# Final FFN result and output store of the block part moved from x[1] to tok[0], with the x_out and F[1]["out"] waits rearranged

A Trainium2 kernel in raw Bass, reviewed for correctness before it was run.

## The reference

~~~python
import numpy as np
import jax
import jax.numpy as jnp
def _softmax(x, axis=-1):
    return jax.nn.softmax(x, axis=axis)
def _gelu(x):
    return jax.nn.gelu(x, approximate=True)
def _silu(x):
    return jax.nn.silu(x)
def _sigmoid(x):
    return jax.nn.sigmoid(x)
def _layernorm(x, axis=-1, eps=1e-05):
    m = jnp.mean(x, axis=axis, keepdims=True)
    v = jnp.var(x, axis=axis, keepdims=True)
    return (x - m) / jnp.sqrt(v + eps)
def _scatter_add(tgt, idx, src, axis=0):
    return tgt.at[idx].add(src)
def _segment_sum(src, seg, n):
    return jax.ops.segment_sum(src, seg, n)
kernel_name = 'mk_hybrid_d1_jaxref_r4_552907'
def setup_inputs(seed: int=0):
    np.random.seed(seed)
    _w = jnp.asarray
    def _L0_attn_a_setup():
        import jax, jax.numpy as jnp
        import numpy as np
        B, L, D = (2, 512, 256)
        H = 16
        DH = D // H
        FACTOR = 0.6
        U = max(1, min(L, int(FACTOR * L)))
        def _split_heads(x):
            b, l, d = x.shape
            return x.reshape(b, l, H, DH).transpose(0, 2, 1, 3)
        key = jax.random.key(seed)
        ks = jax.random.split(key, 9)
        s = 0.02
        return {'x': jax.random.normal(ks[0], (B, L, D), dtype=jnp.float32), 'Wq': jax.random.normal(ks[1], (D, D), dtype=jnp.float32) * s, 'bq': jnp.zeros((D,), dtype=jnp.float32), 'Wk': jax.random.normal(ks[2], (D, D), dtype=jnp.float32) * s, 'bk': jnp.zeros((D,), dtype=jnp.float32), 'Wv': jax.random.normal(ks[3], (D, D), dtype=jnp.float32) * s, 'bv': jnp.zeros((D,), dtype=jnp.float32), 'Wo': jax.random.normal(ks[4], (D, D), dtype=jnp.float32) * s, 'bo': jnp.zeros((D,), dtype=jnp.float32)}
    _L0_attn_a_in = _L0_attn_a_setup()
    def _L0_attn_b_setup():
        import jax, jax.numpy as jnp
        import numpy as np
        D_MODEL = 256
        N_HEADS = 16
        D_K = D_MODEL // N_HEADS
        D_HID = 4 * D_MODEL
        GATE_TEMP = 16.0
        RMS_EPS = 1e-06
        LN_EPS = 1e-05
        def _rmsnorm(x, scale):
            norm = jnp.sqrt(jnp.sum(x * x, axis=-1, keepdims=True))
            rms = norm / np.sqrt(x.shape[-1]).astype(np.float32)
            return x / (rms + RMS_EPS) * scale
        def _silu(x):
            return x * jax.nn.sigmoid(x)
        def _gla(x, wq, wk, wv, wg1, bg1, wg2, bg2, wog, bog, wo):
            xb = jnp.swapaxes(x, 0, 1)
            B, T, C = xb.shape
            H, dk = (N_HEADS, D_K)
            q = (xb @ wq.T).reshape(B, T, H, dk)
            k = (xb @ wk.T).reshape(B, T, H, dk)
            v = (xb @ wv.T).reshape(B, T, H, dk)
            gate_hidden = _silu(xb @ wg1.T + bg1)
            alpha = jax.nn.sigmoid((gate_hidden @ wg2.T + bg2) / GATE_TEMP).reshape(B, T, H, dk)
            qT, kT, vT, aT = (jnp.moveaxis(a, 1, 0) for a in (q, k, v, alpha))
            S0 = jnp.zeros((B, H, dk, dk), xb.dtype)
            def step(S, qkva):
                q_t, k_t, v_t, a_t = qkva
                S = a_t[..., None] * S + k_t[..., :, None] * v_t[..., None, :]
                o_t = jnp.einsum('bhk,bhkv->bhv', q_t, S)
                return (S, o_t)
            S_final, oT = jax.lax.scan(step, S0, (qT, kT, vT, aT))
            o = jnp.moveaxis(oT, 0, 1)
            mu = jnp.mean(o, axis=-1, keepdims=True)
            var = jnp.mean((o - mu) ** 2, axis=-1, keepdims=True)
            o = (o - mu) / jnp.sqrt(var + LN_EPS)
            o = o.reshape(B, T, H * dk)
            out_gate = _silu(xb @ wog.T + bog)
            out = o * out_gate @ wo.T
            return (jnp.swapaxes(out, 0, 1), S_final)
        def _reference_tuple_inner(x, scale1, scale2, wq, wk, wv, wg1, bg1, wg2, bg2, wog, bog, wo, w_gate, w_up, w_down):
            attn_out, new_cache = _gla(_rmsnorm(x, scale1), wq, wk, wv, wg1, bg1, wg2, bg2, wog, bog, wo)
            x = x + attn_out
            normed = _rmsnorm(x, scale2)
            ffn = _silu(normed @ w_gate.T) * (normed @ w_up.T) @ w_down.T
            x = x + ffn
            return (x, new_cache)
        key = jax.random.key(seed)
        ks = jax.random.split(key, 20)
        s = 0.02
        def w(k, shape):
            return jax.random.normal(k, shape, dtype=jnp.float32) * s
        inp = {'x': jax.random.normal(ks[0], (512, 4, D_MODEL), dtype=jnp.float32), 'scale1': jnp.ones((D_MODEL,), jnp.float32), 'scale2': jnp.ones((D_MODEL,), jnp.float32), 'wq': w(ks[1], (D_MODEL, D_MODEL)), 'wk': w(ks[2], (D_MODEL, D_MODEL)), 'wv': w(ks[3], (D_MODEL, D_MODEL)), 'wg1': w(ks[4], (16, D_MODEL)), 'bg1': jnp.zeros((16,), jnp.float32), 'wg2': w(ks[5], (D_MODEL, 16)), 'bg2': jnp.zeros((D_MODEL,), jnp.float32), 'wog': w(ks[6], (D_MODEL, D_MODEL)), 'bog': jnp.zeros((D_MODEL,), jnp.float32), 'wo': w(ks[7], (D_MODEL, D_MODEL)), 'w_gate': w(ks[8], (D_HID, D_MODEL)), 'w_up': w(ks[9], (D_HID, D_MODEL)), 'w_down': w(ks[10], (D_MODEL, D_HID))}
        return inp
    _L0_attn_b_in = _L0_attn_b_setup()
    def _L0_ffn_setup():
        import jax, jax.numpy as jnp
        import numpy as np
        IN_F, OUT_F, BLOCK, NBLK = (256, 1024, 64, 16)
        TOPK = NBLK // 4
        key = jax.random.key(seed)
        ks = jax.random.split(key, 7)
        s = 1.0 / np.sqrt(IN_F)
        s2 = 1.0 / np.sqrt(OUT_F)
        return {'x': jax.random.normal(ks[0], (4, 1024, IN_F), jnp.float32), 'router_w': jax.random.uniform(ks[1], (NBLK, IN_F), jnp.float32, -s, s), 'router_b': jax.random.uniform(ks[2], (NBLK,), jnp.float32, -s, s), 'w1': jax.random.uniform(ks[3], (OUT_F, IN_F), jnp.float32, -s, s), 'b1': jax.random.uniform(ks[4], (OUT_F,), jnp.float32, -s, s), 'w2': jax.random.uniform(ks[5], (IN_F, OUT_F), jnp.float32, -s2, s2), 'b2': jax.random.uniform(ks[6], (IN_F,), jnp.float32, -s2, s2)}
    _L0_ffn_in = _L0_ffn_setup()
    _d = {'L0_attn_a_x': _L0_attn_a_in['x'], 'L0_attn_a_Wq': _L0_attn_a_in['Wq'], 'L0_attn_a_bq': _L0_attn_a_in['bq'], 'L0_attn_a_Wk': _L0_attn_a_in['Wk'], 'L0_attn_a_bk': _L0_attn_a_in['bk'], 'L0_attn_a_Wv': _L0_attn_a_in['Wv'], 'L0_attn_a_bv': _L0_attn_a_in['bv'], 'L0_attn_a_Wo': _L0_attn_a_in['Wo'], 'L0_attn_a_bo': _L0_attn_a_in['bo'], 'L0_attn_b_scale1': _L0_attn_b_in['scale1'], 'L0_attn_b_scale2': _L0_attn_b_in['scale2'], 'L0_attn_b_wq': _L0_attn_b_in['wq'], 'L0_attn_b_wk': _L0_attn_b_in['wk'], 'L0_attn_b_wv': _L0_attn_b_in['wv'], 'L0_attn_b_wg1': _L0_attn_b_in['wg1'], 'L0_attn_b_bg1': _L0_attn_b_in['bg1'], 'L0_attn_b_wg2': _L0_attn_b_in['wg2'], 'L0_attn_b_bg2': _L0_attn_b_in['bg2'], 'L0_attn_b_wog': _L0_attn_b_in['wog'], 'L0_attn_b_bog': _L0_attn_b_in['bog'], 'L0_attn_b_wo': _L0_attn_b_in['wo'], 'L0_attn_b_w_gate': _L0_attn_b_in['w_gate'], 'L0_attn_b_w_up': _L0_attn_b_in['w_up'], 'L0_attn_b_w_down': _L0_attn_b_in['w_down'], 'L0_ffn_router_w': _L0_ffn_in['router_w'], 'L0_ffn_router_b': _L0_ffn_in['router_b'], 'L0_ffn_w1': _L0_ffn_in['w1'], 'L0_ffn_b1': _L0_ffn_in['b1'], 'L0_ffn_w2': _L0_ffn_in['w2'], 'L0_ffn_b2': _L0_ffn_in['b2']}
    _x0 = _d['L0_attn_a_x']
    _d['L0_attn_a_x'] = jax.random.normal(jax.random.fold_in(jax.random.key(seed), 1), (8, 512, 256), dtype=_x0.dtype)
    del _x0
    return _d
def reference(L0_attn_a_x, L0_attn_a_Wq, L0_attn_a_bq, L0_attn_a_Wk, L0_attn_a_bk, L0_attn_a_Wv, L0_attn_a_bv, L0_attn_a_Wo, L0_attn_a_bo, L0_attn_b_scale1, L0_attn_b_scale2, L0_attn_b_wq, L0_attn_b_wk, L0_attn_b_wv, L0_attn_b_wg1, L0_attn_b_bg1, L0_attn_b_wg2, L0_attn_b_bg2, L0_attn_b_wog, L0_attn_b_bog, L0_attn_b_wo, L0_attn_b_w_gate, L0_attn_b_w_up, L0_attn_b_w_down, L0_ffn_router_w, L0_ffn_router_b, L0_ffn_w1, L0_ffn_b1, L0_ffn_w2, L0_ffn_b2):
    def _L0_attn_a_ref(x, Wq, bq, Wk, bk, Wv, bv, Wo, bo):
        import jax, jax.numpy as jnp
        import numpy as np
        B, L, D = (2, 512, 256)
        H = 16
        DH = D // H
        FACTOR = 0.6
        U = max(1, min(L, int(FACTOR * L)))
        def _split_heads(x):
            b, l, d = x.shape
            return x.reshape(b, l, H, DH).transpose(0, 2, 1, 3)
        b, l, _ = x.shape
        scale = 1.0 / jnp.sqrt(jnp.asarray(DH, dtype=x.dtype))
        q = _split_heads(x @ Wq + bq)
        k = _split_heads(x @ Wk + bk)
        v = _split_heads(x @ Wv + bv)
        scores = jnp.einsum('bhqd,bhkd->bhqk', q, k) * scale
        sparsity = scores.max(axis=-1) - scores.mean(axis=-1)
        _, top_idx = jax.lax.top_k(sparsity, U)
        q_sel = jnp.take_along_axis(q, top_idx[..., None], axis=2)
        scores_sel = jnp.einsum('bhud,bhkd->bhuk', q_sel, k) * scale
        attn = jax.nn.softmax(scores_sel, axis=-1)
        out_sel = jnp.einsum('bhuk,bhkd->bhud', attn, v)
        bi = jnp.arange(b)[:, None, None]
        hi = jnp.arange(H)[None, :, None]
        out = jnp.zeros_like(q).at[bi, hi, top_idx].set(out_sel)
        out = out.transpose(0, 2, 1, 3).reshape(b, l, D)
        return out @ Wo + bo
    def _L0_attn_b_ref(x, scale1, scale2, wq, wk, wv, wg1, bg1, wg2, bg2, wog, bog, wo, w_gate, w_up, w_down):
        import jax, jax.numpy as jnp
        import numpy as np
        D_MODEL = 256
        N_HEADS = 16
        D_K = D_MODEL // N_HEADS
        D_HID = 4 * D_MODEL
        GATE_TEMP = 16.0
        RMS_EPS = 1e-06
        LN_EPS = 1e-05
        def _rmsnorm(x, scale):
            norm = jnp.sqrt(jnp.sum(x * x, axis=-1, keepdims=True))
            rms = norm / np.sqrt(x.shape[-1]).astype(np.float32)
            return x / (rms + RMS_EPS) * scale
        def _silu(x):
            return x * jax.nn.sigmoid(x)
        def _gla(x, wq, wk, wv, wg1, bg1, wg2, bg2, wog, bog, wo):
            xb = jnp.swapaxes(x, 0, 1)
            B, T, C = xb.shape
            H, dk = (N_HEADS, D_K)
            q = (xb @ wq.T).reshape(B, T, H, dk)
            k = (xb @ wk.T).reshape(B, T, H, dk)
            v = (xb @ wv.T).reshape(B, T, H, dk)
            gate_hidden = _silu(xb @ wg1.T + bg1)
            alpha = jax.nn.sigmoid((gate_hidden @ wg2.T + bg2) / GATE_TEMP).reshape(B, T, H, dk)
            qT, kT, vT, aT = (jnp.moveaxis(a, 1, 0) for a in (q, k, v, alpha))
            S0 = jnp.zeros((B, H, dk, dk), xb.dtype)
            def step(S, qkva):
                q_t, k_t, v_t, a_t = qkva
                S = a_t[..., None] * S + k_t[..., :, None] * v_t[..., None, :]
                o_t = jnp.einsum('bhk,bhkv->bhv', q_t, S)
                return (S, o_t)
            S_final, oT = jax.lax.scan(step, S0, (qT, kT, vT, aT))
            o = jnp.moveaxis(oT, 0, 1)
            mu = jnp.mean(o, axis=-1, keepdims=True)
            var = jnp.mean((o - mu) ** 2, axis=-1, keepdims=True)
            o = (o - mu) / jnp.sqrt(var + LN_EPS)
            o = o.reshape(B, T, H * dk)
            out_gate = _silu(xb @ wog.T + bog)
            out = o * out_gate @ wo.T
            return (jnp.swapaxes(out, 0, 1), S_final)
        def _reference_tuple_inner(x, scale1, scale2, wq, wk, wv, wg1, bg1, wg2, bg2, wog, bog, wo, w_gate, w_up, w_down):
            attn_out, new_cache = _gla(_rmsnorm(x, scale1), wq, wk, wv, wg1, bg1, wg2, bg2, wog, bog, wo)
            x = x + attn_out
            normed = _rmsnorm(x, scale2)
            ffn = _silu(normed @ w_gate.T) * (normed @ w_up.T) @ w_down.T
            x = x + ffn
            return (x, new_cache)
        return _reference_tuple_inner(x, scale1, scale2, wq, wk, wv, wg1, bg1, wg2, bg2, wog, bog, wo, w_gate, w_up, w_down)[0]
    def _L0_ffn_ref(x, router_w, router_b, w1, b1, w2, b2):
        import jax, jax.numpy as jnp
        import numpy as np
        IN_F, OUT_F, BLOCK, NBLK = (256, 1024, 64, 16)
        TOPK = NBLK // 4
        x_shape = x.shape
        xf = x.reshape(-1, IN_F)
        n = xf.shape[0]
        prob = jax.nn.softmax(xf @ router_w.T + router_b, axis=-1)
        _, idx = jax.lax.top_k(prob, TOPK)
        mask = jnp.zeros((n, NBLK), bool).at[jnp.arange(n)[:, None], idx].set(True)
        w1b = w1.reshape(NBLK, BLOCK, IN_F)
        b1b = b1.reshape(NBLK, BLOCK)
        h = jnp.einsum('nd,ibd->nib', xf, w1b) + b1b
        h = jnp.where(mask[:, :, None], h, jnp.zeros((), h.dtype))
        h = jax.nn.relu(h)
        w2b = w2.reshape(IN_F, NBLK, BLOCK)
        y = jnp.einsum('nib,dib->nd', jnp.where(mask[:, :, None], h, 0.0), w2b) + b2
        return y.reshape(x_shape)
    x = L0_attn_a_x
    x = x + _L0_attn_a_ref(_layernorm(x, axis=-1), L0_attn_a_Wq, L0_attn_a_bq, L0_attn_a_Wk, L0_attn_a_bk, L0_attn_a_Wv, L0_attn_a_bv, L0_attn_a_Wo, L0_attn_a_bo)
    x = x + _L0_ffn_ref(_layernorm(x, axis=-1), L0_ffn_router_w, L0_ffn_router_b, L0_ffn_w1, L0_ffn_b1, L0_ffn_w2, L0_ffn_b2)
    x = x + _L0_attn_b_ref(_layernorm(x, axis=-1), L0_attn_b_scale1, L0_attn_b_scale2, L0_attn_b_wq, L0_attn_b_wk, L0_attn_b_wv, L0_attn_b_wg1, L0_attn_b_bg1, L0_attn_b_wg2, L0_attn_b_bg2, L0_attn_b_wog, L0_attn_b_bog, L0_attn_b_wo, L0_attn_b_w_gate, L0_attn_b_w_up, L0_attn_b_w_down)
    x = x + _L0_ffn_ref(_layernorm(x, axis=-1), L0_ffn_router_w, L0_ffn_router_b, L0_ffn_w1, L0_ffn_b1, L0_ffn_w2, L0_ffn_b2)
    return x
_drawn_inputs = setup_inputs
def setup_inputs(seed=0):
    import zlib
    import numpy as np
    out = dict(_drawn_inputs(seed))
    spreads = {'L0_attn_a_bq': (0.0, 0.356),
     'L0_attn_a_bk': (0.0, 2.0),
     'L0_attn_a_bv': (0.0, 0.1),
     'L0_attn_a_bo': (0.0, 0.1),
     'L0_attn_b_scale1': (1.0, 0.6),
     'L0_attn_b_scale2': (1.0, 0.6),
     'L0_attn_b_bg1': (0.0, 2.0),
     'L0_attn_b_bg2': (0.0, 2.0),
     'L0_attn_b_bog': (0.0, 0.772)}
    factors = {'L0_attn_a_Wk': 3.14,
     'L0_attn_a_Wv': 6.974,
     'L0_attn_b_wg1': 59.454,
     'L0_attn_b_wg2': 51.196,
     'L0_attn_b_w_gate': 2.972,
     'L0_attn_b_w_up': 2.969,
     'L0_attn_b_w_down': 2.964,
     'L0_ffn_b1': 4.953}
    for name, (base, spread) in spreads.items():
        noise = np.random.default_rng([zlib.crc32(name.encode()), seed]).standard_normal(out[name].shape)
        drawn = base * np.exp(spread * noise) if base else spread * noise
        out[name] = jnp.asarray(drawn.astype(out[name].dtype))
    for name, factor in factors.items():
        out[name] = (out[name] * factor).astype(out[name].dtype)
    return out
~~~

## The kernel before

This version passed the check below.

Parts that the change does not touch are left out, as marked.

~~~python
from contextlib import ExitStack
import concourse.bass as bass
from concourse import mybir
ALU = mybir.AluOpType
ACT = mybir.ActivationFunctionType
AX_X = mybir.AxisListType.X
F32 = mybir.dt.float32
F32R = mybir.dt.float32r
BF16 = mybir.dt.bfloat16
P = 128
B, L, D = 8, 512, 256
H, DH = 16, 16
NC = D // P
NT = L // P
HU = P // DH
NPAIR = HU // 2
NMS = NPAIR * NT
HG = 4
OR = DH + 1
KEEP = max(1, min(L, int(0.6 * L)))
DROP = L - KEEP
ROUNDS = -(-DROP // 8)
PADS = ROUNDS * 8 - DROP
BIG = 3.0e38
GONE = -3.2e38
LN_EPS = 1e-5
QS = 0.25
PASSES = ((0, 0), (0, 1), (1, 0))
VZ_STRIDE = 1160
PT_BUFS = 4
DVE_LINKS = 18
DVE_LINKS_B = 50
TASKS = [["V", "X0", "X1", "Q", "K", "O0", "mean", "mx", "O1"],
         ["V", "Q", "K", "O0", "mean", "mx", "O1"]]
TASKS_FIRST = ["X0", "X1", "Q0", "K0", "mean0", "Q1", "K1", "mean1", "V", "mx"]
AT = {"V": 1, "X0": 3, "X1": 4, "Q": 6, "K": 7, "O0": 8, "mean": 9, "mx": 13, "O1": 15}
SCORES_AT = [1, 1, 2, 1, 1, 2, 1, 1, 2, 1, 1, 2, 0, 0, 0, 0]
# ... lines 38 to 42 left out
def per_batch(kinds):
    return sum(t in kinds for g in (0, 1) for t in TASKS[g])
def constant_wait(eng, const):
    eng.wait_ge(const["ready"], const["count"])
class Link:
    def __init__(self, eng, sem, const):
        self.eng, self.sem, self.const, self.base, self.n = eng, sem, const, 0, 0
    def __call__(self, ins, alone=False):
# ... lines 51 to 62 left out
def attention(nc, ctx, dram, sb, ps, sem, const):
# ... lines 64 to 127 left out
    NPRO = len(TASKS_FIRST)
    NTASK = sum(map(len, TASKS))
# ... lines 130 to 132 left out
    def sp(eng):
        ld = lambda out, in_, s: eng.dma_start(out, in_).then_inc(s, 16)
        ld(x_in[:, :, :], dram["x"][0].rearrange("(t p) c -> p t c", p=P), x_loaded)
        for n, name in enumerate(("Wq", "Wk", "Wo")):
# ... lines 137 to 182 left out
    def pool(eng):
# ... lines 184 to 195 left out
        with eng.Fori(0, B - 1) as b:
            eng.wait_ge(xn_ready, b + 1)
            g.dma_start(x_in[:, :, :], dram["x_tiles"][:, bass.ts(b + 1, NT), :]).then_inc(x_next, 16)
            power(b + 1)
    def dve(eng):
# ... lines 201 to 224 left out
        link(v.tensor_scalar(bq[:, :], bq[:, :], QS, None, ALU.mult))
        v.tensor_scalar(bkL[:, :], bk[:, :], float(L), None, ALU.mult).then_inc(w_ready, 1)
        def layer_norm(i):
            if isinstance(i, int):
# ... lines 229 to 236 left out
            link(last)
            v.tensor_scalar(ve[:, :], mv[:, :, 1], LN_EPS, None, ALU.add).then_inc(var_ready, 1)
        def normalise(i):
            eng.wait_ge(rstd_ready, i + 1)
# ... lines 241 to 312 left out
        def step(b, g, last):
# ... lines 314 to 316 left out
            for m in range(NMS):
# ... lines 318 to 324 left out
                for t in todo:
# ... lines 326 to 330 left out
                    elif t[0] == "X":
                        split_x(int(t[1]), 2 * (b + 1) + int(t[1]))
                    elif t in "QK":
                        low("QK".index(t), u + 2, g)
                    elif t[0] == "O":
                        outputs(b, g, int(t[1]), no)
                    elif t == "mx":
                        maxima(u + 1, no, 1 - g)
# ... lines 339 to 348 left out
        eng.wait_ge(sp_in, 16)
        link(v.tensor_scalar(race[:, PADS:], spars[:, ::-1], -1.0, None, ALU.mult))
        for _ in range(ROUNDS):
            link(v.max(top8[:, :], race[:, :]))
            link(v.match_replace(race[:, :], top8[:, :], race[:, :], GONE))
        v.tensor_scalar(sel[:, :], race[:, PADS:][:, ::-1], GONE, None,
                        ALU.not_equal).then_inc(sel_ready, 1)
        eng.wait_ge(selT_done, 1)
        v.tensor_copy(selT[:, :, :], bank[0][:, :].rearrange("p (t r) -> p t r", t=NT)).then_inc(selT_ready, 1)
        return link
    def act(eng):
        a = nc.scalar
        a.dma_start(bq[:, :], dram["bq"]).then_inc(w_in, 16)
        a.dma_start(bk[:, :], dram["bk"]).then_inc(w_in, 16)
        def x_out(c, no):
            eng.wait_ge(task_done, no + 1)
            a.activation(xT[:, c, :], misc[:, :], ACT.Copy).then_inc(xT_ready, 1)
        def high(which, w, g, no):
            bias = (bq, bk)[which]
            eng.wait_ge(task_done, no + 1)
            if which == 0 and not (isinstance(w, int) and w == 0):
                for j in range(NPAIR):
                    eng.wait_ge(st_in[j], 16 * 12 * w)
# ... lines 372 to 385 left out
        eng.wait_ge(w_ready, 1)
        x_out(0, 0)
        x_out(1, 1)
        for w in range(2):
            high(0, w, w, TASKS_FIRST.index(f"Q{w}"))
            high(1, w, w, TASKS_FIRST.index(f"K{w}"))
            mean_out(w, TASKS_FIRST.index(f"mean{w}"))
        def step(b, g, last):
            u = 2 * b + g
            todo = tasks_of(last, g)
            for m in range(NMS):
                exps(u, m)
                for t in todo:
# ... lines 399 to 401 left out
                    if t[0] == "X":
                        x_out(int(t[1]), no)
                    elif t in "QK":
                        high("QK".index(t), u + 2, g, no)
                    elif t == "mean":
                        mean_out(g, no)
                    elif t[0] == "O":
                        o_out(u, int(t[1]))
        with eng.Fori(0, B - 1) as b:
            step(b, 0, False)
# ... lines 412 to 414 left out
    def pe(eng):
# ... lines 416 to 450 left out
        def scores(n, i, buf):
            j, qt = divmod(i, NT)
            if not (isinstance(n, int) and n == 0):
                eng.wait_ge(max_done, n)
            for e in range(2):
# ... lines 456 to 474 left out
        eng.wait_ge(init_done, 5)
        eng.wait_ge(const["ready"], const["count"])
        eng.wait_ge(w_ready, 1)
        eng.wait_ge(stage_free, 3)
# ... lines 479 to 503 left out
        def step(b, g, last):
# ... lines 505 to 507 left out
            for m in range(NMS):
# ... lines 509 to 515 left out
                if m < NMS - 1:
                    eng.wait_ge(exp_done, NMS * u + m + 1)
                    scores_T(m + 1, g)
                elif not (last and g == 1):
                    eng.wait_ge(exp_done, NMS * u + m + 1)
                    eng.wait_ge(m_in, 64 * (u + 2))
# ... lines 522 to 539 left out
        def task(b, last, g, t):
# ... lines 541 to 562 left out
            elif t[0] == "X":
                if t == "X0":
                    eng.wait_ge(xn_ready, b + 2)
                x_task(int(t[1]))
            elif t in "QK":
                eng.wait_ge(xT_split, 2 * (b + 2))
# ... lines 569 to 575 left out
            else:
                gr = int(t[1])
                eng.wait_ge(oT_ready, 2 * u + gr + 2)
                o_task(gr)
# ... lines 580 to 589 left out
    return locals()
def project(nc, dram, sb, ps, sem, const, A):
    xi = [A["x_in"], sb("x_in2", [P, NT, D], F32)]
    om = [A["xn"], sb("xn2", [P, NT, D], F32)]
    hi = [A["xT_hi"], sb("xT_hi2", [P, NC, L], F32R)]
    lo = [A["xT_lo"], sb("xT_lo2", [P, NC, L], F32R)]
    oa, selT, bo_all, w_o, ident = A["oa"], A["selT"], A["bo_all"], A["w_o"], const["ident"]
    x_in, x_biased = sem("p_x_in"), sem("p_x_biased")
    masked, tr_done, hi_ready, lo_ready = sem("p_masked"), sem("p_tr_done"), sem("p_hi"), sem("p_lo")
    prod_done, x1_ready, x1_out = sem("p_prod"), sem("p_x1_ready"), sem("p_x1_out")
    def sp(eng):
        with eng.Fori(0, B // 2) as i:
            eng.wait_ge(x1_out, 32 * (i + 1))
            for p in range(2):
                eng.dma_start(xi[p][:, :, :], dram["x_tiles"][:, bass.ts(2 * i + p, NT), :]).then_inc(x_in, 16)
            for p in range(2):
                eng.wait_ge(x1_ready, 2 * i + p + 1)
                eng.dma_start(dram["x1_tiles"][:, bass.ts(2 * i + p, NT), :], xi[p][:, :, :]).then_inc(x1_out, 16)
        eng.wait_ge(x1_out, 32 + 16 * B)
    def pool(eng):
        with eng.Fori(0, B // 2) as i:
            for p in range(2):
                eng.wait_ge(x_in, 32 * (i + 1))
                nc.gpsimd.tensor_tensor(xi[p][:, :, :], xi[p][:, :, :],
                                        bo_all[:, :].unsqueeze(1).to_broadcast([P, NT, D]),
                                        ALU.add).then_inc(x_biased, 1)
    def dve(eng):
        v = nc.vector
        v.memset(const["tiny"][:, 0:1], 0.0).then_inc(x1_out, 32)
        with eng.Fori(0, B // 2) as i:
            for p in range(2):
                b = 2 * i + p
                v.tensor_tensor(om[p][:, :, :].rearrange("p t (h d) -> p t h d", h=H),
                                oa[:, bass.ts(b, NT), :].rearrange("p t (h d) -> p t h d", h=H),
                                selT[:, :, bass.ts(b, H)].unsqueeze(3).to_broadcast([P, NT, H, DH]),
                                ALU.mult).then_inc(masked, 1)
            for p in range(2):
# ... lines 627 to 631 left out
            for p in range(2):
# ... lines 633 to 635 left out
                for k in range(2):
                    rows = xi[p][:, 2 * k:2 * k + 2, :]
                    last = v.tensor_tensor(rows, ps[:, 4 + 2 * p + k, :].rearrange("p (t c) -> p t c", t=2),
                                           rows, ALU.add)
                last.then_inc(x1_ready, 1)
    def act(eng):
# ... lines 642 to 669 left out
PB = L // 8
NBLK = L // PB
T8 = B
NE, TOPK = 16, 4
HID = 1024
NM = HID // P
OFF = 2.0 ** 100
UNDER = -103.0
RMS_EPS = 1e-6
GATE_TEMP = 16.0
NOUT = 9
# ... lines 681 to 685 left out
MERGED = ["g.T", "g.m0", "f0.ln", "g.m1", "f0.T", "g.m2", "f0.rt", "f0.lg", "g.m3", "f0.mk", *steps("f0.m", 7),
# ... lines 687 to 689 left out
          "f1.m4", "og", "o.mean", "o.ln", "f1.m5", "f1.m6", "o.T", "o.wo", "o.rms", "f1.m7", "f1.end", "o.x"]
assert [n for n in MERGED if n in STREAM0] == STREAM0 and [n for n in MERGED if n not in STREAM0] == STREAM1
def block_part(nc, dram, sb, ps, sem, const):
    ident, minus_half, plus_half = const["ident"], const["minus_half"], const["plus_half"]
    def two(name, shape):
        return [sb(f"{name}{i}", shape, F32R) for i in range(2)]
# ... lines 696 to 704 left out
    x = [sb(f"x{s}", [P, NT, D], F32) for s in range(2)]
    tok = [sb(f"tok{s}", [P, NT, D], F32) for s in range(2)]
    xT = [two(f"xT_b{s}", [P, NC, L]) for s in range(2)]
    hf = [[sb(f"hf{s}{k}", [P, L], F32) for k in range(2)] for s in range(2)]
# ... lines 709 to 735 left out
    F = [site("ffn0", *ffn_kinds), site("ffn1", *ffn_kinds)]
    Z = site("z", "var", "rstd", "ss", "rn", "ghs", "out", "cv", "og", "ogb", "ogs", *tr_kinds)
    R = site("rec", "kd", "pr", "hs", "w")
    O = site("o", "os", "ot", "var", "rs", "wo", *tr_kinds)
    G = site("g", "dm", "pd", "xy", "ss", "rn", "gate", "silu", "up", "hh", "hl", "dn", "out", *tr_kinds)
    ACC = [0, 4]
    RING = [2, 6]
    x_in, x_out = sem("b_x_in"), sem("b_x_out")
    stage_in = [sem(f"b_stage_in{k}") for k in range(2)]
    stage_hi, stage_lo = sem("b_stage_hi"), sem("b_stage_lo")
    small_in, b_init = sem("b_small_in"), sem("b_init")
    b_cleared = sem("b_cleared")
    dve_link = sem("b_dve_link")
    pieces = []
    for name, ws in (("w1", w1), ("w_gate", w_gate), ("w_up", w_up)):
        for c in range(NC):
            pieces.append((dram[name][c * P:(c + 1) * P, :], HID, [t[:, c, :] for t in ws]))
    for name, ws in (("w2", w2), ("w_down", w_down)):
        for k in range(2):
            rows = dram[name][k * NM // 2 * P:(k + 1) * NM // 2 * P, :].rearrange("(m p) n -> p m n", p=P)
            pieces.append((rows, HID, [t[:, k * NM // 2:(k + 1) * NM // 2, :] for t in ws]))
    for name, ws in (("wq", w_q), ("wk", w_k), ("wv", w_v), ("wog", w_og), ("wo", w_o)):
        pieces.append((dram[name].rearrange("(c p) n -> p c n", p=P), NC * D, [t[:, :, :] for t in ws]))
    for name, ws in (("rw", w_r), ("wg1", w_g1)):
        pieces.append((dram[name].rearrange("(c p) n -> p c n", p=P), NC * NE, [t[:, :, 0:NE] for t in ws]))
    pieces.append((dram["wg2"], D, [t[0:NE, :] for t in w_g2]))
    def staged(n):
        src, cols, ws = pieces[n]
        rows = ws[0].shape[0]
        v = stage[n % 2][0:rows, 0:cols]
        if len(ws[0].shape) == 3:
            v = v.rearrange("p (m n) -> p m n", m=ws[0].shape[1])
        return v
    small = [(b1[:, :], "b1"), (bg2[:, :], "bg2"), (s1[:, :], "s1"), (s2[:, :], "s2"), (rb[:, :], "rb"), (bg1[:, :], "bg1")]
    NSMALL = len(small) + 2
    def sp(eng):
        def ld(out, in_, s):
            eng.dma_start(out, in_).then_inc(s, 16)
        eng.wait_ge(*const["a_done"])
        for n, (src, _, _) in enumerate(pieces):
            if n >= 2:
                eng.wait_ge(stage_lo, n - 1)
            ld(staged(n), src, stage_in[n % 2])
            if n == 1:
                for out, name in small:
                    ld(out, dram[name], small_in)
                ld(b2_all[:, :], dram["b2"].partition_broadcast(P), small_in)
                ld(bog_all[:, :], dram["bog"].partition_broadcast(P), small_in)
        def load(i):
            for e in range(2):
                ld(x[0][e * PB:(e + 1) * PB, :, :], dram["x1_blocks"][e, bass.ts(i, PB), :, :], x_in)
        def store(j):
            eng.wait_ge(F[1]["out"], j + 1)
            for e in range(2):
                ld(dram["out_blocks"][e, bass.ts(j, PB), :, :], x[1][e * PB:(e + 1) * PB, :, :], x_out)
        load(0)
        with eng.Fori(1, NBLK) as i:
            eng.wait_ge(G["xy"], i)
            load(i)
            store(i - 1)
        store(NBLK - 1)
        eng.wait_ge(x_out, 32 * NBLK)
    def pool(eng):
        g = nc.gpsimd
        eng.wait_ge(*const["a_done"])
        g.memset(expand[:, :], OFF).then_inc(b_init, 1)
        g.memset(head_sum[:, :], 1.0).then_inc(b_init, 1)
        n = 2
        hs3 = head_sum[:, :].rearrange("p (h d) -> p h d", h=HU)
        for out, base, pattern, mult in (
                (expand[:, :], 0, [[1, HID]], -HID // NE), (expand[:, :], HID // NE - 1, [[-1, HID]], HID // NE),
                (hs3, 0, [[-DH, HU], [0, DH]], 1), (hs3, DH - 1, [[DH, HU], [0, DH]], -1)):
            eng.wait_ge(b_init, n)
            g.affine_select(out=out, in_=out, compare_op=ALU.is_ge, fill=0.0, base=base, pattern=pattern,
                            channel_multiplier=mult).then_inc(b_init, 1)
            n += 1
        for n, (_, _, ws) in enumerate(pieces):
            eng.wait_ge(stage_hi, n + 1)
            g.tensor_tensor(ws[1], staged(n), ws[0].bitcast(F32), ALU.subtract).then_inc(stage_lo, 1)
        def power(src, dst, half, wait, done, i):
            eng.wait_ge(wait, i + 1)
            g.tensor_tensor(dst, src, half, ALU.pow).then_inc(done, 1)
        def std(s, S, i):
            power(ve[s][:, :], rstd[s][:, :], minus_half[:, 0:NT], S["var"], S["rstd"], i)
        def ffn_ln(i, s):
            std(s, F[s], i)
            eng.wait_ge(F[s]["src"], i + 1)
            g.tensor_tensor(x[s][:, :, :], x[s][:, :, :], b2_all[:, :].unsqueeze(1).to_broadcast([P, NT, D]),
                            ALU.add).then_inc(F[s]["biased"], 1)
        def rec(i, t):
            if t == 1:
                eng.wait_ge(Z["cv"], NOUT * (i + 1))
            for c in range(NC):
                eng.wait_ge(R["pr"], 2 * T8 * i + 2 * (t - 1) + c + 1)
                keys = kT[:, c, 0:PB * t].rearrange("p (s n) -> p s n", s=t)
                decay = aT[:, c, PB * t:PB * (t + 1)].unsqueeze(1).to_broadcast([P, t, PB])
                g.tensor_tensor(keys, keys, decay, ALU.mult).then_inc(R["kd"], 1)
        def out_rms(i):
            power(ve[0][:, :], rstd[0][:, :], plus_half[:, 0:NT], G["ss"], G["rn"], i)
        def hand_over(i):
            if not (isinstance(i, int) and i == 0):
                eng.wait_ge(x_out, 32 * i)
            g.tensor_tensor(x[1][:, :, :], x[0][:, :, :], y[:, :, :], ALU.add).then_inc(G["xy"], 1)
        def low_h(i, s, m, S, done):
            eng.wait_ge(S[done], NM * i + m + 1)
            hi, lo = h[s][m % 2]
            g.tensor_tensor(lo[:, :], hf[s][m % 2][:, :], hi[:, :].bitcast(F32), ALU.subtract).then_inc(S["hl"], 1)
        parts = {"f0.ln": lambda i: ffn_ln(i, 0), "f1.ln": lambda j: ffn_ln(j, 1), "z.ln": lambda i: std(0, Z, i),
                 "z.rms": lambda i: power(ve[0][:, :], rstd[0][:, :], plus_half[:, 0:NT], Z["ss"], Z["rn"], i),
                 "o.rms": out_rms, "o.x": hand_over}
        for t in range(T8 - 1):
            parts[f"rec{t}"] = lambda i, t=t: rec(i, t + 1)
        for m in range(NM):
            parts[f"f0.m{m}"] = lambda i, m=m: low_h(i, 0, m, F[0], "relu")
            parts[f"f1.m{m}"] = lambda j, m=m: low_h(j, 1, m, F[1], "relu")
            parts[f"g.m{m}"] = lambda j, m=m: low_h(j, 1, m, G, "hh")
        run(eng, parts)
    def run(eng, parts, link=None, per=0):
        for name in STREAM0:
            if name in parts:
                parts[name](0)
        with eng.Fori(1, NBLK) as i:
            if link:
                link.enter(i - 1, per)
            for name in MERGED:
                if name in parts:
                    parts[name](i if name in STREAM0 else i - 1)
            if link:
                link.leave(NBLK - 1)
        for name in STREAM1:
            if name in parts:
                parts[name](NBLK - 1)
    def dve(eng):
        v = nc.vector
        link = Link(eng, dve_link, const)
        eng.wait_ge(*const["a_done"])
        for t in (*w_r, *w_g1):
            v.memset(t[:, :, :].bitcast(F32), 0.0)
        for t in (*w_g2, *gT):
            v.memset(t[:, :].bitcast(F32), 0.0)
        for s in range(2):
            v.memset(maskT[s][:, :], 0.0)
            last = v.memset(lg[s][:, :, 0:TOPK], BIG)
        last.then_inc(b_cleared, 1)
        eng.wait_ge(small_in, 16 * NSMALL)
        link(v.tensor_scalar(bg2[:, :], bg2[:, :], 1.0 / GATE_TEMP, None, ALU.mult))
        def layer_norm(i, s, out, S):
            for t in range(NT):
                last = v.bn_stats(stat[s][:, t, :], x[s][:, t, :])
            link(last, alone=True)
            for t in range(NT):
                last = v.bn_aggr(mv[s][:, t, :], stat[s][:, t, :])
            link(last)
            v.tensor_scalar(ve[s][:, :], mv[s][:, :, 1], LN_EPS, None, ALU.add).then_inc(S["var"], 1)
            eng.wait_ge(S["rstd"], i + 1)
            for t in range(NT):
                last = v.tensor_scalar(out[:, t, :], x[s][:, t, :], mv[s][:, t, 0:1], rstd[s][:, t:t + 1],
                                       ALU.subtract, ALU.mult)
            return last
        def rms_norm(i, squares, out, S):
            link(v.tensor_tensor(squares, y[:, :, :], y[:, :, :], ALU.mult))
            v.tensor_reduce(ve[0][:, :], squares, AX_X, ALU.add).then_inc(S["ss"], 1)
            eng.wait_ge(S["rn"], i + 1)
            link(v.tensor_scalar(ve[0][:, :], rstd[0][:, :], float(D) ** -0.5, RMS_EPS, ALU.mult, ALU.add))
            link(v.reciprocal(rinv[:, :], ve[0][:, :]))
            for t in range(NT):
                last = v.tensor_scalar(out[:, t, :], y[:, t, :], rinv[:, t:t + 1], None, ALU.mult)
            last.then_inc(S["src"], 1)
        def low(i, s, S, scale=None):
            for c in range(NC):
                eng.wait_ge(S["hi"], NC * i + c + 1)
                v.scalar_tensor_tensor(xT[s][1][:, c, :], ps[:, RING[s] + c, :],
                                       1.0 if scale is None else scale[:, c:c + 1],
                                       xT[s][0][:, c, :].bitcast(F32), ALU.mult, ALU.subtract).then_inc(S["lo"], 1)
        def add_down(i, s, S):
            eng.wait_ge(S["dm"], NM * (i + 1))
            for k in range(2):
                rows = x[s][:, 2 * k:2 * k + 2, :]
                last = v.tensor_tensor(rows, ps[:, ACC[s] + k, :].rearrange("p (t c) -> p t c", t=2), rows, ALU.add)
            return last
        def ffn_ln(i, s):
            if s == 0:
                eng.wait_ge(x_in, 32 * (i + 1))
            layer_norm(i, s, tok[s], F[s]).then_inc(F[s]["src"], 1)
        def choose(i, s):
            S = F[s]
            eng.wait_ge(S["lg"], i + 1)
            logits = ps[:, RING[s] + 1, 0:NT * NE].rearrange("p (t e) -> p t e", t=NT)
            link(v.tensor_reduce(lmax[s][:, :], logits, AX_X, ALU.max))
            link(v.tensor_tensor(lg[s][:, :, TOPK:], logits, lmax[s][:, :].unsqueeze(2).to_broadcast([P, NT, NE]),
                                 ALU.subtract))
            link(v.tensor_scalar(lg[s][:, :, TOPK:], lg[s][:, :, TOPK:], UNDER, None, ALU.max), alone=True)
            for t in range(NT):
                last = v.max(top8[s][:, t, :], lg[s][:, t, :])
            link(last, alone=True)
            for t in range(NT):
                last = v.match_replace(lg_out[s][:, t, :], top8[s][:, t, :], lg[s][:, t, :], GONE)
            link(last)
            v.tensor_scalar(mask[s][:, :, :], lg_out[s][:, :, TOPK:], GONE, 1.0, ALU.is_equal,
                            ALU.subtract).then_inc(S["mk"], 1)
        def f0_end(i):
            eng.wait_ge(F[0]["biased"], i + 1)
            link(add_down(i, 0, F[0]))
        def g_end(j):
            eng.wait_ge(G["xy"], j + 1)
            link(add_down(j, 1, G))
        def f1_end(j):
            eng.wait_ge(F[1]["biased"], j + 1)
            add_down(j, 1, F[1]).then_inc(F[1]["out"], 1)
        def gate_in(i):
            eng.wait_ge(Z["cv"], NOUT * i + 1)
            g_in = hf[0][0][0:NE, :]
            link(v.tensor_copy(gT[0][0:NE, :], g_in))
            v.tensor_tensor(gT[1][0:NE, :], g_in, gT[0][0:NE, :].bitcast(F32), ALU.subtract).then_inc(Z["ghs"], 1)
        def product(i, s):
            t, c = divmod(s, NC)
            if t:
                eng.wait_ge(R["kd"], 2 * (T8 - 1) * i + s - 1)
            if s >= 2:
                eng.wait_ge(R["hs"], 2 * T8 * i + s - 1)
            v.tensor_tensor(pr[c][:, 0:PB * (t + 1)].rearrange("p (s n) -> p s n", n=PB),
                            kT[:, c, 0:PB * (t + 1)].rearrange("p (s n) -> p s n", n=PB),
                            qT[:, c, PB * t:PB * (t + 1)].unsqueeze(1).to_broadcast([P, t + 1, PB]),
                            ALU.mult).then_inc(R["pr"], 1)
        def rec(i, t):
            if t == 0:
                eng.wait_ge(Z["cv"], NOUT * (i + 1))
                product(i, 0)
            for s in (2 * t, 2 * t + 1):
                if s + 1 < 2 * T8:
                    product(i, s + 1)
                c = s % NC
                eng.wait_ge(R["hs"], 2 * T8 * i + s + 1)
                bank = ps[:, RING[0] + c, 0:PB * (t + 1)]
                out = oT[:, c, PB * t:PB * (t + 1)]
                if t == 0:
                    v.tensor_tensor(out, bank, vT[:, c, 0:PB], ALU.mult).then_inc(R["w"], 1)
                    continue
                v.tensor_tensor(w[:, 0:PB * (t + 1)], bank, vT[:, c, 0:PB * (t + 1)], ALU.mult).then_inc(R["w"], 1)
                eng.wait_ge(R["w"], 2 * T8 * i + s + 1)
                last = v.tensor_reduce(out, w[:, 0:PB * (t + 1)].rearrange("p (s n) -> p n s", n=PB), AX_X, ALU.add)
                if s < 2 * T8 - 1:
                    link(last)
                else:
                    last.then_inc(O["os"], 1)
        def og_out(i):
            eng.wait_ge(O["os"], i + 1)
            for k in range(2):
                eng.wait_ge(Z["og"], 2 * i + k + 1)
                last = v.tensor_tensor(og[:, 2 * k:2 * k + 2, :],
                                       ps[:, ACC[0] + k, :].rearrange("p (t c) -> p t c", t=2),
                                       bog_all[:, :].unsqueeze(1).to_broadcast([P, 2, D]), ALU.add)
            last.then_inc(Z["ogb"], 1)
        tokh = tok[0][:, :, :].rearrange("p t (h d) -> p (t h) d", d=DH)
        def o_mean(i):
            for k in range(2):
                eng.wait_ge(O["ot"], 2 * i + k + 1)
                last = v.tensor_reduce(mu[:, 2 * k * H:2 * (k + 1) * H],
                                       ps[:, ACC[0] + k, :].rearrange("p (g d) -> p g d", d=DH), AX_X, ALU.add)
            link(last)
            link(v.tensor_scalar(mu[:, :], mu[:, :], 1.0 / DH, None, ALU.mult))
            for k in range(2):
                part = slice(2 * k * H, 2 * (k + 1) * H)
                last = v.tensor_tensor(tokh[:, part, :], ps[:, ACC[0] + k, :].rearrange("p (g d) -> p g d", d=DH),
                                       mu[:, part].unsqueeze(2).to_broadcast([P, 2 * H, DH]), ALU.subtract)
            link(last)
        def o_ln(i):
            sqh = sq_rows.rearrange("p t (h d) -> p (t h) d", d=DH)
            link(v.tensor_tensor(sqh, tokh, tokh, ALU.mult))
            link(v.tensor_reduce(var[:, :], sqh, AX_X, ALU.add))
            v.tensor_scalar(var[:, :], var[:, :], 1.0 / DH, LN_EPS, ALU.mult, ALU.add).then_inc(O["var"], 1)
            eng.wait_ge(Z["ogs"], i + 1)
            link(v.tensor_tensor(tok[0][:, :, :], tok[0][:, :, :], og, ALU.mult))
            eng.wait_ge(O["rs"], i + 1)
            link(v.reciprocal(rs[:, :], rs[:, :]))
            link(v.scalar_tensor_tensor(mu[:, :], var[:, :], -0.5, rs[:, :], ALU.mult, ALU.mult))
            link(v.tensor_tensor(mu[:, :], mu[:, :], rs[:, :], ALU.mult))
            link(v.scalar_tensor_tensor(rs[:, :], mu[:, :], 1.5, rs[:, :], ALU.add, ALU.mult))
            v.tensor_tensor(tokh, tokh, rs[:, :].unsqueeze(2).to_broadcast([P, NT * H, DH]),
                            ALU.mult).then_inc(O["src"], 1)
        def o_add(i):
            for k in range(2):
                eng.wait_ge(O["wo"], 2 * i + k + 1)
                rows = y[:, 2 * k:2 * k + 2, :]
                last = v.tensor_tensor(rows, ps[:, ACC[0] + k, :].rearrange("p (t c) -> p t c", t=2), rows, ALU.add)
            link(last)
        def o_rms(i):
            if not (isinstance(i, int) and i == 0):
                eng.wait_ge(F[1]["tr"], NC * i)
            rms_norm(i, sq_rows, tok[1], G)
        def gated(j, m):
            eng.wait_ge(G["silu"], NM * j + m + 1)
# ... lines 1028 to 1034 left out
        parts = {"f0.ln": lambda i: ffn_ln(i, 0), "f0.T": lambda i: low(i, 0, F[0]), "f0.lg": lambda i: choose(i, 0),
                 "f0.end": f0_end, "z.ln": lambda i: link(layer_norm(i, 0, y, Z)),
                 "z.rms": lambda i: rms_norm(i, tok[0][:, :, :], tok[0], Z), "z.T": lambda i: low(i, 0, Z, s1),
                 "z.o0": gate_in, "og": og_out, "o.mean": o_mean, "o.ln": o_ln, "o.T": lambda i: low(i, 0, O),
                 "o.wo": o_add, "o.rms": o_rms, "g.T": lambda j: low(j, 1, G, s2),
# ... lines 1040 to 1048 left out
    def act(eng):
        a = nc.scalar
        eng.wait_ge(*const["a_done"])
        eng.wait_ge(b_cleared, 1)
        for n, (_, _, ws) in enumerate(pieces):
            eng.wait_ge(stage_in[n % 2], 16 * (n // 2 + 1))
            a.activation(ws[0], staged(n), ACT.Copy).then_inc(stage_hi, 1)
        def high(i, s, S, scale=None):
            for c in range(NC):
                eng.wait_ge(S["tr"], NC * i + c + 1)
                out, src = xT[s][0][:, c, :], ps[:, RING[s] + c, :]
                if scale is None:
                    a.activation(out, src, ACT.Copy).then_inc(S["hi"], 1)
                else:
# ... lines 1063 to 1115 left out
    def pe(eng):
        t_ = nc.tensor
        def transposed(i, s, S):
            eng.wait_ge(S["src"], i + 1)
            for c in range(NC):
                for t in range(NT):
                    last = t_.transpose(ps[:, RING[s] + c, t * P:(t + 1) * P], tok[s][:, t, c * P:(c + 1) * P],
                                        ident[:, :])
                last.then_inc(S["tr"], 1)
        def channels(bank, ws, m, s, close=True):
# ... lines 1126 to 1131 left out
            return last
        def rows(ws, done):
            for t in range(NT):
                n = 0
                for c in range(NC):
                    for a, k in PASSES:
                        last = t_.matmul(ps[:, ACC[0] + t // 2, (t % 2) * D:(t % 2 + 1) * D],
                                         xT[0][a][:, c, t * P:(t + 1) * P], ws[k][:, c, :],
                                         start=n == 0, stop=n == NC * len(PASSES) - 1)
# ... lines 1141 to 1143 left out
        def down(i, s, m, ws, S):
            eng.wait_ge(S["hl"], NM * i + m + 1)
            for t in range(NT):
                for n, (a, k) in enumerate(PASSES):
                    last = t_.matmul(ps[:, ACC[s] + t // 2, (t % 2) * D:(t % 2 + 1) * D],
                                     h[s][m % 2][a][:, t * P:(t + 1) * P], ws[k][:, m, :],
                                     start=m == 0 and n == 0 and t % 2 == 0,
# ... lines 1151 to 1155 left out
        def logits(i, s):
            constant_wait(eng, const)
            eng.wait_ge(F[s]["lt"], i + 1)
            for t in range(NT):
# ... lines 1160 to 1195 left out
        def rec(i, t):
            for s in (2 * t, 2 * t + 1):
                c = s % NC
                eng.wait_ge(R["pr"], 2 * T8 * i + s + 1)
                if s >= 2:
                    eng.wait_ge(R["w"], 2 * T8 * i + s - 1)
                t_.matmul(ps[:, RING[0] + c, 0:PB * (t + 1)], head_sum[:, :], pr[c][:, 0:PB * (t + 1)],
                          start=True, stop=True).then_inc(R["hs"], 1)
            if t == T8 - 2:
                rows(w_og, Z["og"])
        def o_back(i):
            eng.wait_ge(O["os"], i + 1)
            eng.wait_ge(Z["ogb"], i + 1)
            for t in range(NT):
                for c in range(NC):
                    at = (t % 2) * D + c * P
                    last = t_.transpose(ps[:, ACC[0] + t // 2, at:at + P], oT[:, c, t * P:(t + 1) * P], ident[:, :])
                if t % 2:
                    last.then_inc(O["ot"], 1)
        def o_wo(i):
            eng.wait_ge(O["lo"], NC * (i + 1))
            rows(w_o, O["wo"])
        def gated(j, m):
            if m == 0:
# ... lines 1220 to 1249 left out
def build(nc, dram):
    ctx = ExitStack()
    with ctx:
        sb = lambda name, shape, dt: ctx.enter_context(nc.sbuf_tensor(name, shape, dt))
        sem = lambda name: ctx.enter_context(nc.semaphore(name))
        ps = ctx.enter_context(nc.psum_tensor("ps", [P, 8, 512], F32))
# ... lines 1256 to 1258 left out
        const_ready = sem("const_ready")
        tiny = sb("tiny", [P, 2], F32)
        const = {"ident": ident, "minus_half": minus_half, "plus_half": plus_half, "ready": const_ready, "count": 5, "tiny": tiny}
        arena = ExitStack()
        sb_a = lambda name, shape, dt: arena.enter_context(nc.sbuf_tensor(name, shape, dt))
        with arena:
            A = attention(nc, ctx, dram, sb_a, ps, sem, const)
            A2 = project(nc, dram, sb_a, ps, sem, const, A)
        const["a_done"] = (A2["x1_out"], 32 + 16 * B)
        second = lambda name, shape, dt: ctx.enter_context(nc.sbuf_tensor(name, shape, dt))
        BB = block_part(nc, dram, second, ps, sem, const)
# ... lines 1270 to 1276 left out
        def _(eng):
            nc.gpsimd.memset(ident[:, :], 0.0).then_inc(const_ready, 1)
            nc.gpsimd.memset(minus_half[:, :], -0.5).then_inc(const_ready, 1)
            nc.gpsimd.memset(plus_half[:, :], 0.5).then_inc(const_ready, 1)
            nc.gpsimd.memset(tiny[:, :], 0.0).then_inc(const_ready, 1)
            eng.wait_ge(const_ready, 4)
            nc.gpsimd.affine_select(out=ident[:, :], in_=ident[:, :], compare_op=ALU.not_equal, fill=1.0,
# ... lines 1284 to 1288 left out
        def _(eng):
            eng.wait_ge(const_ready, const["count"])
            A["dve"](eng)
            eng.wait_ge(A["selT_ready"], 1)
# ... lines 1293 to 1304 left out
_NAMES = {"x": "L0_attn_a_x", "Wq": "L0_attn_a_Wq", "Wk": "L0_attn_a_Wk", "Wv": "L0_attn_a_Wv", "Wo": "L0_attn_a_Wo",
# ... lines 1306 to 1311 left out
_TRANSPOSED = ("w1", "w2", "rw", "wq", "wk", "wv", "wog", "wo", "wg1", "wg2", "w_gate", "w_up", "w_down")
_COLUMNS = ("bq", "bk", "b1", "bg2", "s1", "s2")
_ONE_COLUMN = ("rb", "bg1")
def kernel(**inputs):
# ... lines 1316 to 1321 left out
    for key, name in _NAMES.items():
# ... lines 1323 to 1331 left out
        dram[key] = nc.dram_tensor(f"in_{key}_dram", a.shape, _mybir.dt.from_np(a.dtype), kind="ExternalInput").ap()
    out = nc.dram_tensor("out_dram", (B, L, D), F32, kind="ExternalOutput").ap()
    x1 = nc.dram_tensor("x1_dram", (B, L, D), F32).ap()
    dram["spars"] = nc.dram_tensor("spars_dram", (B * H, L), F32).ap()
    dram["x_tiles"] = dram["x"].rearrange("b (t p) c -> p (b t) c", p=P)
    dram["x1_tiles"] = x1.rearrange("b (t p) c -> p (b t) c", p=P)
    dram["x1_blocks"] = x1.rearrange("(t e) l c -> e l t c", e=2)
    dram["out_blocks"] = out.rearrange("(t e) l c -> e l t c", e=2)
    build(nc, dram)
    r = _run(nc, [arrays], core_ids=[0])
    return r.results[0]["out_dram"]
~~~

## The change

The last residual add of stream 1 now writes its result to `tok[0]`, and the output DMA reads from there. `x[1]` is then free as soon as that add has run, so the Pool `hand_over` waits only for the DVE add and no longer for the store to reach DRAM. The store's completion is instead awaited at the next trip's `f0.ln`, the first writer of `tok[0]`. `x_out` starts at 32 so that the waits have the same form on every trip.

~~~diff
--- before.py
+++ after.py
@@ -786,16 +786,16 @@
                 ld(x[0][e * PB:(e + 1) * PB, :, :], dram["x1_blocks"][e, bass.ts(i, PB), :, :], x_in)
         def store(j):
             eng.wait_ge(F[1]["out"], j + 1)
             for e in range(2):
-                ld(dram["out_blocks"][e, bass.ts(j, PB), :, :], x[1][e * PB:(e + 1) * PB, :, :], x_out)
+                ld(dram["out_blocks"][e, bass.ts(j, PB), :, :], tok[0][e * PB:(e + 1) * PB, :, :], x_out)
         load(0)
         with eng.Fori(1, NBLK) as i:
             eng.wait_ge(G["xy"], i)
             load(i)
             store(i - 1)
         store(NBLK - 1)
-        eng.wait_ge(x_out, 32 * NBLK)
+        eng.wait_ge(x_out, 32 * (NBLK + 1))
     def pool(eng):
         g = nc.gpsimd
         eng.wait_ge(*const["a_done"])
         g.memset(expand[:, :], OFF).then_inc(b_init, 1)
@@ -833,9 +833,9 @@
         def out_rms(i):
             power(ve[0][:, :], rstd[0][:, :], plus_half[:, 0:NT], G["ss"], G["rn"], i)
         def hand_over(i):
             if not (isinstance(i, int) and i == 0):
-                eng.wait_ge(x_out, 32 * i)
+                eng.wait_ge(F[1]["out"], i)
             g.tensor_tensor(x[1][:, :, :], x[0][:, :, :], y[:, :, :], ALU.add).then_inc(G["xy"], 1)
         def low_h(i, s, m, S, done):
             eng.wait_ge(S[done], NM * i + m + 1)
             hi, lo = h[s][m % 2]
@@ -876,8 +876,9 @@
         for s in range(2):
             v.memset(maskT[s][:, :], 0.0)
             last = v.memset(lg[s][:, :, 0:TOPK], BIG)
         last.then_inc(b_cleared, 1)
+        v.memset(const["tiny"][:, 0:1], 0.0).then_inc(x_out, 32)
         eng.wait_ge(small_in, 16 * NSMALL)
         link(v.tensor_scalar(bg2[:, :], bg2[:, :], 1.0 / GATE_TEMP, None, ALU.mult))
         def layer_norm(i, s, out, S):
             for t in range(NT):
@@ -906,17 +907,21 @@
                 eng.wait_ge(S["hi"], NC * i + c + 1)
                 v.scalar_tensor_tensor(xT[s][1][:, c, :], ps[:, RING[s] + c, :],
                                        1.0 if scale is None else scale[:, c:c + 1],
                                        xT[s][0][:, c, :].bitcast(F32), ALU.mult, ALU.subtract).then_inc(S["lo"], 1)
-        def add_down(i, s, S):
+        def add_down(i, s, S, out=None):
+            out = out or x[s]
             eng.wait_ge(S["dm"], NM * (i + 1))
             for k in range(2):
                 rows = x[s][:, 2 * k:2 * k + 2, :]
-                last = v.tensor_tensor(rows, ps[:, ACC[s] + k, :].rearrange("p (t c) -> p t c", t=2), rows, ALU.add)
+                last = v.tensor_tensor(out[:, 2 * k:2 * k + 2, :],
+                                       ps[:, ACC[s] + k, :].rearrange("p (t c) -> p t c", t=2), rows, ALU.add)
             return last
         def ffn_ln(i, s):
             if s == 0:
                 eng.wait_ge(x_in, 32 * (i + 1))
+                if not isinstance(i, int):
+                    eng.wait_ge(x_out, 32 * i)
             layer_norm(i, s, tok[s], F[s]).then_inc(F[s]["src"], 1)
         def choose(i, s):
             S = F[s]
             eng.wait_ge(S["lg"], i + 1)
@@ -940,9 +945,11 @@
             eng.wait_ge(G["xy"], j + 1)
             link(add_down(j, 1, G))
         def f1_end(j):
             eng.wait_ge(F[1]["biased"], j + 1)
-            add_down(j, 1, F[1]).then_inc(F[1]["out"], 1)
+            if isinstance(j, int):
+                eng.wait_ge(x_out, 32 * (j + 1))
+            add_down(j, 1, F[1], tok[0]).then_inc(F[1]["out"], 1)
         def gate_in(i):
             eng.wait_ge(Z["cv"], NOUT * i + 1)
             g_in = hf[0][0][0:NE, :]
             link(v.tensor_copy(gT[0][0:NE, :], g_in))
~~~

## The check

The check is the build for the chip, then a run in the instruction-level simulator with its race detector on. The run must end, and the outputs must be finite and agree with the reference within bounds. The ways it can end:

A. it passes
B. a data race: two accesses to the same memory (SBUF, PSUM or DRAM) that nothing orders, a PSUM bank conflict among them
C. a semaphore race: a wait that different increments can meet, or an increment or clear that is not ordered with a wait and can change what the wait sees
D. deadlock or hang: instructions wait on each other for ever, whether the build finds the cycle, the simulator stops, or the run times out
E. NaN or inf turns up in an output or on the way
F. wrong values: finite, but they differ from the reference by more than the check allows
G. a read of memory that was never written or still holds another tile's data, or an access out of bounds
H. the build refuses the kernel: no space, an operand or instruction that the hardware rules do not allow, or a check of the builder such as low-precision accumulation
I. the chip stops the program with an error

## The review, before the run

**tok[0], write after earlier reads.** In trip i the order ends `"o.T", "o.wo", "o.rms", "f1.m7", "f1.end", "o.x"`. The last stream 0 reader of `tok[0]` is PE's transpose in `o.T`. DVE's own `o.T` is `low(i, 0, O)`, which waits `S["hi"]`; ACT raises that only after `S["tr"]`, which PE raises on the last transpose of each chunk. DVE therefore reaches `f1.end` with those reads finished. After `o.T`, `o.rms` writes `sq_rows` and `tok[1]`, and `o.x` uses `x` and `y`. `sq_rows` cannot be `tok[0]`, because `o_ln` squares `tokh` into it and uses `tokh` afterwards.

**tok[0], store against the next writer.** `store(j)` waits `F[1]["out"]` at j+1, raised by the second add. The next writer is `f0.ln(i)` with i = j+2. Before it, `x_out` holds 32 from the memset plus 32 for each of stores 0 to i-2, which is 32·i. The wait is `eng.wait_ge(x_out, 32 * i)`, so every increment so far is required. For i = 1 the memset alone meets it, and no store exists yet. Later `tok[0]` writes in the trip follow on the same engine.

**Epilogue.** No `f0.ln` precedes `f1_end(7)`, so the integer branch waits 32·8 = 256. That is 32 plus stores 0 to 6. SP's last wait is 32·9 = 288 = 32 + 8·32. Inside the loop `j` is the expression `i - 1`, so the branch is skipped and the trip's `f0.ln` already covers it.

**Semaphore mixing on x_out.** The memset's +32 precedes any store's +16 increments, since the first store waits `F[1]["out"]` from a later DVE instruction. `store(j+1)` needs `f1_end(j+1)`, which comes after DVE has seen `store(j)` complete, so two stores are never in flight together. The two DMAs of one store are only ever awaited as a pair. `project` seeds `x1_out` in the same way.

**x[1].** `hand_over(i)` overwrites it after `F[1]["out"] >= i`, which is `f1_end(i-1)`, its last reader. The store no longer reads it. Pool's bias add is earlier on Pool and is also ordered through `F[1]["biased"]`. `g_end` still waits `G["xy"]`.

**Deadlock.** DVE at `f0.ln(i)` needs `store(i-2)`, which SP issues in trip i-1 after `F[1]["out"] >= i-1`, raised in DVE trip i-1. That SP trip first needs `hand_over(i-2)`, from an earlier trip. SP's `load(i)` comes after `store(i-2)` and before `store(i-1)`. Pool's `o.x` in trip i needs only `f1.end` of the same trip. No cycle appears.

**x[0] and y.** `load(i)` still waits `G["xy"] >= i`. `y` is rewritten only after waits that imply the hand-over.

**Shapes, dtypes and numerics.** `tok[0]` and `x[1]` are both `[P, NT, D]` F32 with the same partition layout, and both halves are written before the DMA. The add has one PSUM and one SBUF input, as before. The arithmetic is unchanged. `add_down` keeps its default for `f0_end` and `g_end`. No `link` call is added or removed, so the per-trip count stands.

**tiny.** The new memset of `const["tiny"][:, 0:1]` follows the `a_done` wait, whose 160 includes the earlier DVE memset's 32. A hidden reader on another engine in the block part would be a race, but none is visible.

**Least trust.** `out = out or x[s]` depends on a tensor handle being true in Python, and the omitted lines could hold an alias of `tok[0]`. A default object is true. An alias confined to stream 0 between `z.T` and `o.mean` would do no harm.

Chances: A 0.90, B 0.04, C 0.015, D 0.015, E 0.003, F 0.01, G 0.004, H 0.012, I 0.001.

Forecast: A.

## The result

The version passed the check.

## An earlier try

An earlier version of this change failed with a data race:

~~~text
RaceCondition: Single-core race (core 0)
WRITE(tok0) without proper synchronization with prior op READ(tok0) that updates b_x_out to 240, but this WRITE only waited on b_x_out >= 224. The prior op is SDMA packets on HWDGE queue of SP (qSPDynamicHW) engines 0,1,2,3,4,5,6,7,8,9,10,11,12,13,14,15 (#926 on engine 0).
Prior Instruction I-456 :  SP DMACopy out=[dt.float32@out_dram_set:R[SP_tmp_454][[256, 64], [262144, 4], [1, 256]], R64[SP_bcreg1_lo:SP_bcreg1_hi]] in=[dt.float32@tok0_set:[[1024, 64], [256, 4], [1, 256]], R64[SP_bcreg1_lo:SP_bcreg1_hi]] queue=qSPDynamicHW mode=Copy oob_is_err=True cce_op=AluOpType.bypass single_packet=False ant_dge_precooked=False  update:S[b_x_out]+=16
Current Instruction I-2507 : DVE TensorTensor wait:S[ffn1_dm]>=64 out=[dt.float32@tok0_set:[[1024, 128], [1, 512]]] in=[dt.float32@ps_set+2048:[[4096, 128], [1, 512]], dt.float32@x1_set:[[1024, 128], [1, 512]]] op=AluOpType.add 
~~~

From that version to this one:

~~~diff
--- before.py
+++ after.py
@@ -940,18 +940,20 @@
                             ALU.subtract).then_inc(S["mk"], 1)
         def f0_end(i):
             eng.wait_ge(F[0]["biased"], i + 1)
             link(add_down(i, 0, F[0]))
         def g_end(j):
             eng.wait_ge(G["xy"], j + 1)
             link(add_down(j, 1, G))
         def f1_end(j):
             eng.wait_ge(F[1]["biased"], j + 1)
+            if isinstance(j, int):
+                eng.wait_ge(x_out, 32 * (j + 1))
             add_down(j, 1, F[1], tok[0]).then_inc(F[1]["out"], 1)
         def gate_in(i):
             eng.wait_ge(Z["cv"], NOUT * i + 1)
             g_in = hf[0][0][0:NE, :]
             link(v.tensor_copy(gT[0][0:NE, :], g_in))
             v.tensor_tensor(gT[1][0:NE, :], g_in, gT[0][0:NE, :].bitcast(F32), ALU.subtract).then_inc(Z["ghs"], 1)
         def product(i, s):
             t, c = divmod(s, NC)
             if t:
~~~

## Which parts matter

Each of these was run through the same check:

- the change without its part at lines 797 to 797 (from `eng.wait_ge(x_out, 32 * NBLK)`) of the kernel before: failed with a semaphore race ("SemaphoreRace: The program ends on core 0 but no engine of the core is ordered after these semaphore increments. Wait for each on core 0 before the program ends (a plain Pool drain also waits for Pool's own DMAs): /   semaphore $231 b_x_out: SP (I-465) (incremented it to 272), SP (I-466) (incremented it to 288)")
- the change without its part at lines 837 to 880 (from `eng.wait_ge(x_out, 32 * i)`) of the kernel before: deadlocked ("DeadlockException: Deadlock detected! / simulate(): machine quiescent with 28 timeline(s) still parked — deadlock: /   core 0 I-1864: parked on SemWait { wait: SyncWait { sync_type: semaphore, id: 231, ant_name: Some("b_x_out"), wait_mode: sem_ge_reg, wait_value: None, wait_reg: Some("DVE_tmp_1861") }, receive_overhead_ns: 7 }")
- the change without its part at lines 919 to 944 (from `layer_norm(i, s, tok[s], F[s]).then_inc(F[s]["src"], 1)`) of the kernel before: gave wrong values ("output 0 (8, 512, 256): relative error 1.019e+00 (under 2e-2 is asked for); farthest at (7, 112, 145): -0.12492344528436661 for 14.86752700805664")

## Why

**The epilogue write of `tok[0]`.** `PB = L // 8` is 64, so `NBLK` is 8 and the loop runs trips 1 to 7. In trip i, `f0.ln(i)` waits `32 * i`. `x_out` then holds 32 from the memset plus 32 for each of stores 0 to i-2, so the wait needs every one of them.

The add of trip i whose result the store sends out is `f1_end(i-1)`. It comes later on DVE, so it inherits that wait. `f1_end(7)` stands after the loop with no `f0.ln(8)` before it. The last wait DVE would have made is 32·7 = 224, which covers stores 0 to 5 and not store 6.

The earlier try failed there. The write I-2507 carries `wait:S[ffn1_dm]>=64`, which is `NM * (7 + 1)`, so it is `f1_end(7)`. The read it raced with raises `b_x_out` to 240, which is 224 + 16, the first DMA of store 6. The added lines `if isinstance(j, int):` and `eng.wait_ge(x_out, 32 * (j + 1))` wait for 256 and close it.

**The seed.** The run without the Pool and seed part deadlocked. On DVE in trip 1, `eng.wait_ge(x_out, 32 * i)` in `f0.ln` comes first and `f1_end(0)` later. SP's `store(0)` waits for `F[1]["out"]`, which only `f1_end(0)` raises. Without the seed, DVE waits for a store that waits for a later DVE instruction. The report names a DVE register wait on `b_x_out`, which fits. With the memset's +32, trip 1 passes at once.

That run also put back Pool's old wait. Keeping the seed with the old Pool wait is not run. By count, `32 * i` would then cover only stores 0 to i-2, and so would not order `hand_over(i)` after `f1_end(i-1)` has read `x[1]`.

**The end of the program.** `32 * (NBLK + 1)` is 288, the seed plus eight stores. With the old 256, the tool reported that no engine is ordered after the increments to 272 and 288, those of store 7.

**Writer and store must move together.** The run without lines 919 to 944 took out the `f0.ln` wait and the whole `f1_end` change, while the store still read `tok[0]`. The add wrote `x[1]` again, so the store sent out whatever stream 0 had left in `tok[0]`. Hence the relative error of 1.019.

**`x[1]`.** `hand_over(i)` waits `F[1]["out"] >= i`, raised by `f1_end(i-1)`, the last reader of `x[1]` now that the store reads `tok[0]`.

**PE reads of `tok[0]`.** The transposes of `o.T` finish before ACT raises `S["hi"]`. DVE waits for that in `low(i, 0, O)`, ahead of `f1.end`.

**Not settled.** In the run without lines 919 to 944, `f0.ln` overwrote `tok[0]` with no wait on `x_out`, yet the report is wrong values and not a race. One candidate is `load(i)`, which SP issues after `store(i-2)` and which `f0.ln(i)` awaits through `x_in`. The Trainium skill's page on DMA says that within one queue of one engine, a later descriptor's completion means the earlier one has finished reading. Whether the detector used this is not shown. Leaving out the in-loop wait alone is not run. The epilogue has no later load, so it has no such cover.

## On a chip

No chip run is shown. The Trainium skill's page "DMA: Bandwidth & Descriptors" says a DMA's semaphore must be 0 at first DMA use, and its page "Trainium Kernel Development and Optimization" says compute semaphores increment by 1. Here a Vector memset seeds `x_out` with 32, and the kernel before already did this to `x1_out`, so a simulator pass leaves that open.

## The review in hindsight

The review was right. The deciding step was to count the peeled part apart from the loop: "No `f0.ln` precedes `f1_end(7)`, so the integer branch waits 32·8 = 256." The earlier try raced exactly there, with 224 awaited and 240 raised by the prior read.

Its count for the first trip ("the memset alone meets it") and for SP's last wait (288) were each borne out by a run with that part left out.

One line was thin: "`y` is rewritten only after waits that imply the hand-over" names no line. The chain is `z.ln(i+1)` after `f0.ln(i+1)`, which waits `x_in` for `load(i+1)`, which SP issues only after `eng.wait_ge(G["xy"], i)` with its loop variable at i+1, so after `hand_over(i)`. The conclusion stands.

## What to carry to other kernels

When a buffer's reuse is guarded by a wait at the head of each loop trip, count the peeled epilogue separately, because it may write the buffer without passing that wait. When a wait moves to an earlier point and a seed makes its form uniform, check the first trip for a wait on work the same engine starts later, and check that every wait on that semaphore, the final one included, counts the seed; whether a seeded DMA semaphore holds on a chip is left open here. When a result moves to another buffer, its writer, the store and every guard must move together.
